# A change to a kernel

A Trainium2 kernel in Tile for eight cores. Each change is traced through the code before it is run; then its result is given, and at the end why.

## The inputs

The reference program's inputs, by name, type and shape, before any split over the cores:

~~~text
L0_attn_x: bfloat16 [8, 512, 128]
L0_ffn_gate_weight: bfloat16 [64, 128]
L0_ffn_e_bias: bfloat16 [64]
L0_ffn_w1: bfloat16 [64, 64, 128]
L0_ffn_w2: bfloat16 [64, 128, 64]
L0_ffn_w3: bfloat16 [64, 64, 128]
L0_ffn_shared_gate: bfloat16 [128, 128]
L0_ffn_shared_up: bfloat16 [128, 128]
L0_ffn_shared_down: bfloat16 [128, 128]
~~~

## The kernel

This version passes the check below.

~~~python
import ml_dtypes
import numpy as np
import concourse.bass as bass
from concourse import mybir
BF = mybir.dt.bfloat16
FP16 = mybir.dt.float16
F32 = mybir.dt.float32
ACT = mybir.ActivationFunctionType
ALU = mybir.AluOpType
AX = mybir.AxisListType
GROUPS = [list(range(8))]
def input_shard_spec():
    a = ("core_a", "core_b", "hbm")
    return {
        "L0_attn_x": (a, None, None),
        "L0_ffn_w1": (a, None, None),
        "L0_ffn_w2": (a, None, None),
        "L0_ffn_w3": (a, None, None),
    }
def kernel(tc, ins, outs):
    nc = tc.nc
    x, gate, ebias = ins["L0_attn_x"], ins["L0_ffn_gate_weight"], ins["L0_ffn_e_bias"]
    w1, w2, w3 = ins["L0_ffn_w1"], ins["L0_ffn_w2"], ins["L0_ffn_w3"]
    sg, su, sd = ins["L0_ffn_shared_gate"], ins["L0_ffn_shared_up"], ins["L0_ffn_shared_down"]
    out = outs[0]
    bf = ml_dtypes.bfloat16
    ident = np.eye(128, dtype=np.float32)
    c = np.arange(896)[None, :]
    ustep = (c - 384 >= np.arange(128)[:, None]).astype(np.float32)
    cb_np = np.concatenate([ustep, np.repeat(np.eye(128)[:, :64], 64, axis=1)], axis=1).astype(bf)
    p = np.arange(128)
    rmask = np.stack([((p % 32) // 8 == r).astype(np.float32) for r in range(4)], axis=1)
    tiny = np.broadcast_to(-(np.arange(64) + 1) * 1e-20, (128, 64)).astype(np.float32)
    hmask = (p[:, None] // 8 == np.arange(16)[None, :]).astype(np.float32)
    ca_np = np.concatenate([ident.astype(bf), np.concatenate([rmask, hmask], axis=1).view(bf)], axis=1)
    cf_np = np.concatenate([tiny, ident], axis=1).astype(np.float32)
    lt_np = (np.arange(8)[None, :] < np.arange(8)[:, None]).astype(np.float32)
    ca_d = nc.inline_tensor(ca_np, name="ca_tab")
    cb_d = nc.inline_tensor(cb_np, name="cb_tab")
    cf_d = nc.inline_tensor(cf_np, name="cf_tab")
    lt_d = nc.inline_tensor(lt_np, name="lt_tab")
    wk_d = nc.dram_tensor("wk_dram", [64, 512], BF)
    from contextlib import ExitStack
    BANK = 2048
    NPE = 0
    with ExitStack() as es:
        cp = es.enter_context(tc.sbuf_pool(name="const", bufs=1))
        wp = es.enter_context(tc.sbuf_pool(name="work", bufs=2))
        pp = es.enter_context(tc.psum_pool(name="pp", bufs=1))
        def ptile(shape, dt, tag, bank, bufs=1):
            return pp.tile(shape, dt, name=tag, tag=tag, offset=bank * BANK, bufs=bufs)
        def rt(shape, dt=F32):
            return ptile(shape, dt, "rt", 6, 2)
        nmh = cp.tile([128, 1], F32, name="nmh")
        nc.gpsimd.memset(nmh[:], -0.5)
        zero = cp.tile([128, 512], BF, name="zero")
        nc.vector.memset(zero[:], 0.0)
        def warm(n, width=512):
            pz = rt([128, 512])
            for _ in range(n):
                nc.tensor.matmul(pz[:, 0:width], zero[:, 0:128], zero[:, 0:width], start=True, stop=True)
        warm(5)
        ca = cp.tile([128, 168], BF, name="ca")
        nc.scalar.dma_start(out=ca[:], in_=ca_d[:, :])
        x_sb = cp.tile([128, 4, 128], BF, name="x_sb")
        nc.sync.dma_start(out=x_sb[:], in_=x[0].rearrange("(k p) d -> p k d", p=128))
        cf = cp.tile([128, 192], F32, name="cf")
        nc.sync.dma_start(out=cf[:], in_=cf_d[:, :])
        idb = ca[:, 0:128]
        rm, hm = ca[:, 128:136].bitcast(F32), ca[:, 136:168].bitcast(F32)
        tiny_t, idf = cf[:, 0:64], cf[:, 64:192]
        graw = cp.tile([64, 128], BF, name="graw")
        nc.sync.dma_start(out=graw[:], in_=gate[:, :])
        w13raw = cp.tile([128, 2, 4, 128], BF, name="w13raw")
        w2raw = cp.tile([128, 8, 64], BF, name="w2raw")
        nc.sync.dma_start(out=w13raw[:, 0], in_=w1.rearrange("e f h -> (e f) h").rearrange("(q p) h -> p q h", p=128))
        nc.sync.dma_start(out=w13raw[:, 1], in_=w3.rearrange("e f h -> (e f) h").rearrange("(q p) h -> p q h", p=128))
        nc.sync.dma_start(out=w2raw[:], in_=w2.rearrange("e h f -> h e f"))
        eb_b = cp.tile([128, 64], BF, name="eb_b")
        nc.sync.dma_start(out=eb_b[:], in_=ebias[:].unsqueeze(0).broadcast_to([128, 64]))
        sraw = cp.tile([128, 3, 128], BF, name="sraw")
        nc.sync.dma_start(out=sraw[:, 0], in_=sg[:, :])
        nc.sync.dma_start(out=sraw[:, 1], in_=su[:, :])
        nc.sync.dma_start(out=sraw[:, 2], in_=sd[:, :])
        cb = cp.tile([128, 896], BF, name="cb")
        nc.sync.dma_start(out=cb[:], in_=cb_d[:, 0:896])
        ust = cb[:, 0:896]
        sel = cp.tile([64, 4096], BF, name="sel")
        nc.sync.dma_start(out=sel[:], in_=cb_d[0:64, 896:4992])
        pid = nc.sync.partition_id()
        lt = cp.tile([64, 8], F32, name="lt")
        nc.sync.dma_start(out=lt[:], in_=lt_d[bass.ds(pid, 1), :].broadcast_to([64, 8]))
        xT = cp.tile([128, 512], BF, name="xT")
        pt = ptile([128, 512], BF, "tt", 4)
        for k in range(4):
            nc.tensor.transpose(pt[:, k * 128 : (k + 1) * 128], x_sb[:, k], idb)
        xm = cp.tile([128, 4, 512], BF, name="xm")
        musum = cp.tile([128, 1], F32, name="musum")
        nc.scalar.activation(xT[:], pt[:], ACT.Copy, accum_out=musum[:])
        nc.vector.tensor_scalar(xm[:, 0], pt[:], rm[:, 0:1], None, ALU.mult)
        warm(2)
        muf = cp.tile([128, 16], F32, name="muf")
        mub = cp.tile([128, 2, 16], BF, name="mub")
        nc.vector.tensor_scalar(muf[:], hm, musum[:], 1.0 / 512, ALU.mult, ALU.mult)
        nc.vector.tensor_copy(mub[:, 0], muf[:])
        nc.vector.tensor_tensor(mub[:, 1], muf[:], mub[:, 0], ALU.subtract)
        V = cp.tile([128, 64, 9], FP16, name="V")
        ck = cp.tile([128, 64], F32, name="ck")
        PE = {mybir.EngineType.PE}
        def prep_values():
            for r in range(1, 4):
                nc.vector.tensor_scalar(xm[:, r], xT[:], rm[:, r : r + 1], None, ALU.mult)
            pkey = rt([128, 4, 16])
            for k in range(4):
                for c in range(2):
                    nc.tensor.matmul(pkey[:, k], xT[:, k * 128 : (k + 1) * 128], mub[:, c], start=(c == 0), stop=(c == 1))
            nc.scalar.activation(ck[:], pkey[:].rearrange("p k h -> p (k h)"), ACT.Exp, scale=-1.0)
            nc.vector.tensor_copy(V[:, :, 8], ck[:])
            nc.vector.tensor_tensor(
                V[:, :, 0:8],
                x_sb[:].rearrange("p k (h d) -> p (k h) d", d=8),
                ck[:].unsqueeze(2).broadcast_to([128, 64, 8]),
                ALU.mult,
            )
        wmine = cp.tile([128, 3, 512], BF, name="wmine")
        wall = cp.tile([128, 8, 3, 512], BF, name="wall")
        sT = cp.tile([128, 3, 128], BF, name="sT")
        gT = cp.tile([128, 64], F32, name="gT")
        ebp = cp.tile([128, 64], F32, name="ebp")
        def prep_weights():
            for m in range(3):
                ptw = rt([128, 512], BF)
                for q in range(4):
                    src = w13raw[:, m, q] if m < 2 else w2raw[:].rearrange("p e f -> p (e f)")[:, q * 128 : (q + 1) * 128]
                    nc.tensor.transpose(ptw[:, q * 128 : (q + 1) * 128], src, idb)
                    if q == 1:
                        yield
                nc.vector.tensor_copy(wmine[:, m], ptw[:])
                yield
            pts = rt([128, 512], BF)
            for m in range(3):
                nc.tensor.transpose(pts[:, m * 128 : (m + 1) * 128], sraw[:, m], idb)
            nc.tensor.transpose(pts[:, 384:448], graw[:], idb[0:64, 0:64])
            yield
            nc.vector.tensor_copy(sT[:], pts[:, 0:384].rearrange("p (a b) -> p a b", a=3))
            nc.vector.tensor_copy(gT[:], pts[:, 384:448])
            nc.vector.tensor_scalar(ebp[:], eb_b[:], 0.5, None, ALU.add)
            yield
            with tc.collective(replica_groups=GROUPS, shared_outs=[wall[:]], sems=1) as cc:
                (recv,) = cc.sems
                cc.remote_dma_broadcast_einops(
                    wall[:].rearrange("p r m f -> p r (m f)"),
                    wmine[:].rearrange("p m f -> p (m f)"),
                    remote_sem=recv,
                    repeat="R p f -> S p R f",
                )
                yield
                cc.wait_inc(recv, 16, acquire=[wall[:]])
            yield
        x1 = cp.tile([128, 4, 128], F32, name="x1")
        x1T = cp.tile([128, 512], BF, name="x1T")
        Msel = cp.tile([128, 4, 64], BF, name="Msel")
        wTs = cp.tile([64, 512], F32, name="wTs")
        estash = cp.tile([128, 6, 16, 128], BF, name="estash")
        stash_ix = {(1, 0): 0, (2, 0): 1, (3, 0): 2, (2, 1): 3, (3, 1): 4, (3, 2): 5}
        def ln_stats(src):
            st = wp.tile([128, 6], F32, name="st")
            nc.vector.bn_stats(st[:], src)
            mv = wp.tile([128, 2], F32, name="mv", bufs=3)
            nc.vector.bn_aggr(mv[:], st[:])
            ve = wp.tile([128, 1], F32, name="ve")
            rs = wp.tile([128, 1], F32, name="rs", bufs=3)
            nc.gpsimd.tensor_scalar(ve[:], mv[:, 1:2], 1.0, 1e-5, ALU.mult, ALU.add)
            nc.gpsimd.tensor_tensor(rs[:], ve[:], nmh[:], ALU.pow)
            return mv, rs
        def layernorm(dst, src):
            mv, rs = ln_stats(src)
            nc.vector.tensor_scalar(dst, src, mv[:, 0:1], rs[:], ALU.subtract, ALU.mult)
        units = []
        for s_, nr in ((0, 1), (1, 1), (2, 2), (3, 4)):
            for r0 in range(0, 4, nr):
                for gp in range(2):
                    units.append((s_, gp, r0, nr))
        def scores(s, gp, r0, nr, fill=0):
            nk = 4 - s
            ps = ptile([128, 2, 512], F32, "S", 0, 2)
            for b in range(fill):
                nc.tensor.matmul(ps[:, b], zero[:, 0:128], zero[:], start=True, stop=True)
            for i in range(nr):
                for jj in range(nk):
                    j = s + jj
                    for b in range(2):
                        g = 2 * gp + b
                        nc.tensor.matmul(
                            ps[:, b, (i * nk + jj) * 128 : (i * nk + jj + 1) * 128],
                            xm[32 * g : 32 * g + 32, r0 + i, j * 128 : (j + 1) * 128],
                            xT[32 * g : 32 * g + 32, s * 128 : (s + 1) * 128],
                            start=True,
                            stop=True,
                        )
            es_t = wp.tile([128, 2, 512], BF, name="es_t", bufs=5)
            nc.scalar.activation(es_t[:, :, 0 : nr * nk * 128], ps[:, :, 0 : nr * nk * 128], ACT.Exp)
            return es_t
        def keep_transposed(s, gp, r0, nr, es_t):
            nk = 4 - s
            if nk == 1:
                return
            ptt = ptile([128, nk - 1, 2, nr, 128], BF, "tt", 4)
            for jj in range(1, nk):
                for b in range(2):
                    for i in range(nr):
                        nc.tensor.transpose(ptt[:, jj - 1, b, i], es_t[:, b, (i * nk + jj) * 128 : (i * nk + jj + 1) * 128], idb)
            i0 = stash_ix[(s + 1, s)]
            h0 = 8 * gp + r0
            dst = estash[:, i0 : i0 + nk - 1, :].rearrange("p c (g r) k -> p c g r k", r=4)[:, :, 2 * gp : 2 * gp + 2, r0 : r0 + nr]
            if nr == 1:
                nc.vector.tensor_copy(dst[:, :, :, 0], ptt[:, :, :, 0])
            else:
                nc.vector.tensor_copy(dst[:, 0], ptt[:, 0])
        def pv(s, gp, r0, nr, es_t, po):
            nk = 4 - s
            for b in range(2):
                for i in range(nr):
                    h = 8 * gp + 4 * b + r0 + i
                    for j in range(4):
                        lhs = (
                            es_t[:, b, (i * nk + j - s) * 128 : (i * nk + j - s + 1) * 128]
                            if j >= s
                            else estash[:, stash_ix[(s, j)], h]
                        )
                        nc.tensor.matmul(po[:, h], lhs, V[:, j * 16 + h], start=(j == 0), stop=(j == 3))
        def route(s, po):
            rc = wp.tile([128, 16], F32, name="rc")
            nc.vector.reciprocal(rc[:], po[:, :, 8])
            att = wp.tile([128, 128], F32, name="att")
            nc.vector.tensor_tensor(
                att[:].rearrange("p (h d) -> p h d", d=8),
                po[:, :, 0:8],
                rc[:].unsqueeze(2).broadcast_to([128, 16, 8]),
                ALU.mult,
            )
            yield 0
            ys = wp.tile([128, 128], F32, name="ys", bufs=3)
            nc.vector.tensor_tensor(ys[:], att[:], x_sb[:, s], ALU.add)
            mv, rs = ln_stats(ys[:])
            yield 1
            nc.vector.tensor_scalar(x1[:, s], ys[:], mv[:, 0:1], rs[:], ALU.subtract, ALU.mult)
            yield 2
            p1 = rt([128, 128])
            nc.tensor.transpose(p1[:], x1[:, s], idf)
            yield 3
            x1Tf = wp.tile([128, 128], F32, name="x1Tf")
            nc.vector.tensor_copy(x1Tf[:], p1[:])
            if s == 3:
                nc.scalar.copy(x1T[:, s * 128 : (s + 1) * 128], p1[:])
            else:
                nc.gpsimd.tensor_copy(x1T[:, s * 128 : (s + 1) * 128], x1Tf[:])
            yield 4
            pl = rt([128, 64])
            nc.tensor.matmul(pl[:], x1Tf[:], gT[:], start=True, stop=True)
            th = wp.tile([128, 64], F32, name="th", bufs=3)
            nc.scalar.activation(th[:], pl[:], ACT.Tanh, scale=0.5)
            sc = wp.tile([128, 64], F32, name="sc", bufs=3)
            nc.gpsimd.tensor_scalar(sc[:], th[:], 0.5, 0.5, ALU.mult, ALU.add)
            yield 5
            sfc = wp.tile([128, 64], F32, name="sfc")
            nc.vector.scalar_tensor_tensor(sfc[:], th[:], 0.5, ebp[:], ALU.mult, ALU.add)
            m8 = wp.tile([128, 8, 8], F32, name="m8")
            for gidx in range(8):
                nc.vector.max(m8[:, gidx], sfc[:, gidx * 8 : (gidx + 1) * 8])
            gs = wp.tile([128, 8], F32, name="gs")
            nc.vector.tensor_tensor(gs[:], m8[:, :, 0], m8[:, :, 1], ALU.add)
            gm = wp.tile([128, 8], F32, name="gm")
            nc.vector.max(gm[:], gs[:])
            yield 6
            tmp = wp.tile([128, 64], F32, name="tmp", bufs=3)
            nc.vector.scalar_tensor_tensor(
                tmp[:].rearrange("p (a b) -> p a b", b=8),
                gs[:].unsqueeze(2).broadcast_to([128, 8, 8]),
                gm[:, 3:4],
                sfc[:].rearrange("p (a b) -> p a b", b=8),
                ALU.is_ge,
                ALU.mult,
            )
            nc.vector.tensor_tensor(tmp[:], tmp[:], tiny_t, ALU.add)
            t8 = wp.tile([128, 8], F32, name="t8", bufs=3)
            nc.vector.max(t8[:], tmp[:])
            nc.vector.tensor_scalar(Msel[:, s], tmp[:], t8[:, 7:8], None, ALU.is_ge)
            yield 7
            wu = wp.tile([128, 64], F32, name="wu", bufs=3)
            den = wp.tile([128, 1], F32, name="den")
            nc.vector.scalar_tensor_tensor(wu[:], tmp[:], t8[:, 7:8], sc[:], ALU.is_ge, ALU.mult, accum_out=den[:])
            nc.vector.tensor_scalar(den[:], den[:], 1e-20, 0.4, ALU.add, ALU.mult)
            nc.vector.reciprocal(den[:], den[:])
            nc.gpsimd.tensor_scalar(wu[:], wu[:], den[:], None, ALU.mult)
            yield 8
            pw = rt([64, 128])
            nc.tensor.transpose(pw[:], wu[:], idf)
            yield 9
            nc.scalar.copy(wTs[:, s * 128 : (s + 1) * 128], pw[:])
            yield 10
        prs = cp.tile([128, 17, 2, 512], BF, name="prs")
        def wtile(j, m):
            return sT[:, m] if j == 32 else wall[:, j // 4, m, (j % 4) * 128 : (j % 4 + 1) * 128]
        def ffn_in(q, t, pool):
            n = (t * 16 + q) % 3
            pgu = ptile([128, 2, 2, 256], F32, "S", 0, 2) if n < 2 else ptile([128, 2, 2, 256], F32, "X", 4)
            tok = slice(256 * t, 256 * t + 256)
            k = 2 if q < 16 else 1
            for m in range(2):
                for i in range(k):
                    nc.tensor.matmul(pgu[:, m, i], wtile(2 * q + i, m), x1T[:, tok], start=True, stop=True)
            sl = wp.tile([128, 2, 256], BF, name="sl", bufs=4)
            nc.scalar.activation(sl[:, 0:k], pgu[:, 0, 0:k], ACT.Silu)
            if q < 16 and pool:
                ub = wp.tile([128, 2, 256], BF, name="ub", bufs=3)
                nc.scalar.copy(ub[:], pgu[:, 1])
                nc.gpsimd.tensor_tensor(prs[:, q, :, tok], ub[:], sl[:], ALU.mult)
            else:
                nc.vector.tensor_tensor(prs[:, q, 0:k, tok], pgu[:, 1, 0:k], sl[:, 0:k], ALU.mult)
        pws = prep_weights()
        R = {}
        plan = {9: [0], 11: [0], 12: [0], 13: [0], 14: [0], 15: [0], 16: [0], 17: [1, 0], 18: [0, 1], 19: [0, 1], 20: [1], 21: [2, 1]}
        mixed = {mybir.EngineType.PE, mybir.EngineType.Activation, mybir.EngineType.DVE, mybir.EngineType.Pool}
        with tc.manual_schedule(engines=mixed):
            ets = {n: scores(*units[n]) for n in range(2)}
            prep_values()
            warm(2)
            po = {}
            for n in range(len(units) + 1):
                if n + 2 < len(units):
                    ets[n + 2] = scores(*units[n + 2], 1 if n + 2 < 20 and n > 13 else 2 if n > 13 else 0)
                if n < 3:
                    warm(1 if n else 2)
                if n < len(units):
                    keep_transposed(*units[n], ets[n])
                if n < 2:
                    warm(1)
                if n > 0:
                    u = units[n - 1]
                    if u[1] == 0 and u[2] == 0:
                        po[u[0]] = ptile([128, 16, 9], F32, "po", 5)
                    pv(*u, ets.pop(n - 1), po[u[0]])
                    if n == len(units) or units[n][0] != u[0]:
                        R[u[0]] = route(u[0], po[u[0]])
                        next(R[u[0]])
                for b in plan.get(n, []):
                    next(R[b])
                if 5 <= n < 14 or n == 21:
                    next(pws)
            nxt = iter([(q, t) for t in range(2) for q in range(17)])
            def ffn(k=1, pool=None):
                for _ in range(k):
                    ffn_in(*next(nxt), pool)
            next(R[3])
            next(R[2])
            next(R[2])
            ffn(1, True)
            next(R[2])
            next(R[1])
            next(R[3])
            next(R[3])
            next(R[2])
            ffn(1, True)
            next(R[1])
            next(R[3])
            next(R[3])
            ffn(2, True)
            next(R[2])
            next(R[2])
            next(R[3])
            next(R[3])
            ffn(1, True)
            pc = rt([64, 512])
            for s in range(4):
                nc.tensor.matmul(pc[:], Msel[:, s], ust[:, 384 - 128 * s : 896 - 128 * s], start=(s == 0), stop=(s == 3))
            cmine = cp.tile([64, 1], F32, name="cmine")
            nc.vector.tensor_copy(cmine[:], pc[:, 511:512])
            call = cp.tile([64, 8, 1], F32, name="call")
            with tc.collective(replica_groups=GROUPS, shared_outs=[call[:]], sems=1) as cc:
                (recv,) = cc.sems
                cc.remote_dma_broadcast_einops(call[:], cmine[:], remote_sem=recv, repeat="R p f -> S p R f")
                for b in (1, 2, 3):
                    next(R[b])
                ffn(1, False)
                for b in (1, 2, 3):
                    next(R[b])
                    next(R[b])
                ffn(1, False)
                cc.wait_inc(recv, 16, acquire=[call[:]])
            ffn(1, False)
        cl = cp.tile([64, 8], F32, name="cl")
        nc.vector.tensor_tensor(cl[:], call[:].rearrange("p r f -> p (r f)"), lt[:], ALU.mult)
        thr = cp.tile([64, 1], F32, name="thr")
        nc.vector.reduce_sum(thr[:], cl[:], axis=AX.X)
        nc.vector.tensor_scalar(thr[:], thr[:], -1.0, 128.5, ALU.mult, ALU.add)
        wk = cp.tile([64, 512], BF, name="wk")
        nc.vector.scalar_tensor_tensor(wk[:], pc[:], thr[:], wTs[:], ALU.is_le, ALU.mult)
        nc.sync.dma_start(out=wk_d[:, :], in_=wk[:])
        wbc = cp.tile([128, 32, 512], BF, name="wbc")
        for t in range(2):
            for q in range(NPE // 2, 16, 5):
                q1 = min(16, q + 5)
                for h in range(2):
                    nc.sync.dma_start(
                        out=wbc[64 * h : 64 * h + 64, 2 * q : 2 * q1, 256 * t : 256 * t + 256],
                        in_=wk_d[4 * q : 4 * q1, 256 * t : 256 * t + 256]
                        .rearrange("(j e) t -> e j t", e=2)[h]
                        .unsqueeze(0)
                        .broadcast_to([64, 2 * (q1 - q), 256]),
                    )
        for q, t in nxt:
            ffn_in(q, t, q % 4 == 1)
        for q in range(NPE // 2):
            pb_ = ptile([128, 2, 512], F32, "S", 0, 2)
            for i in range(2):
                j = 2 * q + i
                nc.tensor.matmul(pb_[:, i], sel[:, j * 128 : (j + 1) * 128], wk[:], start=True, stop=True)
            nc.scalar.copy(wbc[:, 2 * q : 2 * q + 2], pb_[:])
        fin = cp.tile([128, 4, 128], BF, name="fin")
        every = cp.tile([128, 8, 2, 256], BF, name="every")
        for t in range(2):
            pacc = ptile([128, 2, 128], F32, "pacc", 6, 2)
            nc.tensor.matmul(pacc[:].rearrange("p a b -> p (a b)"), zero[:, 0:128], zero[:, 0:256], start=True, stop=False, skip_group_check=True)
            for q in [16] + list(range(16)):
                if q < 16:
                    pw_ = wp.tile([128, 2, 256], BF, name="pwt", bufs=4)
                    eng = nc.gpsimd if q % 4 == 3 else nc.vector
                    eng.tensor_tensor(
                        pw_[:], prs[:, q, :, 256 * t : 256 * t + 256], wbc[:, 2 * q : 2 * q + 2, 256 * t : 256 * t + 256], ALU.mult
                    )
                for i in range(2 if q < 16 else 1):
                    for s in range(2):
                        lhs = pw_[:, i, s * 128 : (s + 1) * 128] if q < 16 else prs[:, 16, 0, 256 * t + s * 128 : 256 * t + (s + 1) * 128]
                        nc.tensor.matmul(pacc[:, s], lhs, wtile(2 * q + i, 2), start=False, stop=(q == 15 and i == 1), skip_group_check=True)
            for s in range(2):
                y2 = wp.tile([128, 128], F32, name="y2")
                nc.vector.tensor_tensor(y2[:], pacc[:, s], x1[:, 2 * t + s], ALU.add)
                layernorm(fin[:, 2 * t + s], y2[:])
            with tc.collective(replica_groups=GROUPS, shared_outs=[every[:, :, t]], sems=1) as cc:
                (recv,) = cc.sems
                cc.remote_dma_broadcast_einops(
                    every[:, :, t],
                    fin[:, 2 * t : 2 * t + 2].rearrange("p a b -> p (a b)"),
                    remote_sem=recv,
                    repeat="R p f -> S p R f",
                )
                cc.wait_inc(recv, 16, acquire=[every[:, :, t]])
            for s in range(2):
                (nc.sync if s == 0 else nc.scalar).dma_start(
                    out=out.rearrange("r (k p) d -> k p r d", p=128)[2 * t + s],
                    in_=every[:, :, t, s * 128 : (s + 1) * 128],
                )
~~~

## The check

Each version is built for the chip and then run in the instruction-level simulator with its race detector on. The run must end, and the outputs must be finite and agree with the reference within bounds. A version can fail by a data race, a semaphore race, a deadlock, NaN or inf, wrong values, a read of memory that it has not written, or a refusal by the build. The simulator fills memory that was never written with NaN and refuses most reads of bytes that still belong to an earlier tile. Tile gives a tile its slot at its first write; tiles of one tag take their slots in the order in which the code first writes them, while other ready work may be reordered; a deadlock over slots is found when the kernel is built. The race detector takes semaphore waits and drains, with what follows from them, as order. Queue order serves between TensorE's matmuls and transposes, except in the row-tile case below; on another engine it does not order a compute instruction's write after an earlier compute instruction's read, whatever the distance. It also counts as data races, when nothing orders them, two engines on one PSUM bank and 32-partition quadrant, reads included; two matmuls from different row tiles of one tiling mode into one bank and quadrant; and two Pool instructions in which different Q7 cores both read or both write the same 16 partitions, the cores being counted from each operand's start partition. A wait on an engine's compute instruction covers its earlier compute instructions. Most reads of SBUF or PSUM bytes last written under another tensor's name are refused, padding included.

## Change 1, to the kernel above

~~~diff
--- before.py
+++ after.py
@@ -50,7 +50,7 @@
         def ptile(shape, dt, tag, bank, bufs=1):
             return pp.tile(shape, dt, name=tag, tag=tag, offset=bank * BANK, bufs=bufs)
         def rt(shape, dt=F32):
-            return ptile(shape, dt, "rt", 6, 2)
+            return ptile(shape, dt, "rt", 7)
         nmh = cp.tile([128, 1], F32, name="nmh")
         nc.gpsimd.memset(nmh[:], -0.5)
         zero = cp.tile([128, 512], BF, name="zero")
@@ -91,7 +91,7 @@
         lt = cp.tile([64, 8], F32, name="lt")
         nc.sync.dma_start(out=lt[:], in_=lt_d[bass.ds(pid, 1), :].broadcast_to([64, 8]))
         xT = cp.tile([128, 512], BF, name="xT")
-        pt = ptile([128, 512], BF, "tt", 4)
+        pt = ptile([128, 512], BF, "tt", 4, 2)
         for k in range(4):
             nc.tensor.transpose(pt[:, k * 128 : (k + 1) * 128], x_sb[:, k], idb)
         xm = cp.tile([128, 4, 512], BF, name="xm")
@@ -205,7 +205,7 @@
             nk = 4 - s
             if nk == 1:
                 return
-            ptt = ptile([128, nk - 1, 2, nr, 128], BF, "tt", 4)
+            ptt = ptile([128, nk - 1, 2, nr, 128], BF, "tt", 4, 2)
             for jj in range(1, nk):
                 for b in range(2):
                     for i in range(nr):
@@ -339,14 +339,14 @@
                 if n > 0:
                     u = units[n - 1]
                     if u[1] == 0 and u[2] == 0:
-                        po[u[0]] = ptile([128, 16, 9], F32, "po", 5)
+                        po[u[0]] = ptile([128, 16, 9], F32, "po", 6)
                     pv(*u, ets.pop(n - 1), po[u[0]])
                     if n == len(units) or units[n][0] != u[0]:
                         R[u[0]] = route(u[0], po[u[0]])
                         next(R[u[0]])
                 for b in plan.get(n, []):
                     next(R[b])
-                if 5 <= n < 14 or n == 21:
+                if 2 <= n < 11 or n == 21:
                     next(pws)
             nxt = iter([(q, t) for t in range(2) for q in range(17)])
             def ffn(k=1, pool=None):
@@ -371,7 +371,7 @@
             next(R[3])
             next(R[3])
             ffn(1, True)
-            pc = rt([64, 512])
+            pc = ptile([64, 512], F32, "pc", 6)
             for s in range(4):
                 nc.tensor.matmul(pc[:], Msel[:, s], ust[:, 384 - 128 * s : 896 - 128 * s], start=(s == 0), stop=(s == 3))
             cmine = cp.tile([64, 1], F32, name="cmine")
~~~

### Trace

1. The hunks in order:
 - `rt`: tag "rt" goes from banks 6 and 7 (two slots) to bank 7 (one slot).
 - `pt`: tag "tt" becomes two slots, banks 4 and 5.
 - `ptt`: the same tag, two slots.
 - `po`: bank 5 to bank 6.
 - `next(pws)`: runs at n = 2..10 and 21 instead of 5..13 and 21.
 - `pc`: leaves "rt" for its own tag "pc", bank 6.

2. Sizes. The largest `ptt` is s=0: 3·2·1·128 bf16 = 1536 bytes; `pt` is 1024. Each fits a 2 KiB bank. `po` is 16·9·4 = 576 bytes; `pc` is 512 fp32 = 2048 bytes, exactly a bank. No new matmul output crosses a bank, which the Trainium skill's PSUM page requires.

3. Shared banks. "X" (4096 bytes at bank 4) covers banks 4 and 5, now both "tt"; the last `ptt` is read before the loop ends, and `ffn` starts after it. `pc` on bank 6 follows `po[3]`, whose readers are the reciprocal and multiply in the first step of `R[3]`. `pacc` on 6 and 7 comes after `wk` reads `pc`. Each older tile's last reader stands earlier in the code, so these orders are consistent.

4. Does "rt" with one slot suffice for `prep_weights`? Units number 8+8+4+2 = 22. Steps of `pws`: n=2 writes half of `ptw` m=0, n=3 finishes and copies it; n=4 and 5 do m=1; n=6 and 7 do m=2; n=8 writes `pts`, n=9 copies it; n=10 broadcasts; n=21 waits. `warm` uses "rt" only through n=2, and at n=2 it precedes `next(pws)`. `R[0]` starts at n=8 (yield 0), and at n=9 reaches yield 1, neither touching "rt". No second "rt" tile appears while a `ptw` or `pts` is open.

5. Routes inside the loop. `p1` is open from yield 3 to yield 4, `pw` from yield 9 to yield 10, `pl` within one step.
 - R[0]: n=11→2, 12→3 (`p1`), 13→4 (read), 14→5 (`pl`), 15→6, 16→7, 17→8, 18→9 (`pw`), 19→10 (read).
 - R[1]: n=16→0, 17→1, 18→2, 19→3 (`p1`, after R[0] reads `pw`, since the plan is [0, 1]), 20→4, 21→5.
 - R[2]: n=20→0, 21→1. R[3]: n=22→0.
 One slot holds through the loop.

6. After the loop, by hand: `next(R[3])`→1; `next(R[2])`→2; `next(R[2])`→3, writes `p1` of R[2]; `ffn`; `next(R[2])`→4, reads it; `next(R[1])`→6; `next(R[3])`→2; `next(R[3])`→3, writes `p1` of R[3]; then `next(R[2])`→5, which runs `pl = rt([128, 64])` and `nc.tensor.matmul(pl[:], x1Tf[:], gT[:], ...)`. Is `p1` of R[3] finished by then? Its readers, `nc.vector.tensor_copy(x1Tf[:], p1[:])` and, for s == 3, `nc.scalar.copy(x1T[...], p1[:])`, come only at R[3]→4, after one `ffn` and R[1]→7. So two "rt" tiles are open at once. Formerly the second took the other bank.

7. Could reordering let the readers go first? The block is `tc.manual_schedule(engines=mixed)` over PE, Activation, DVE and Pool, so code order holds on each. The `pl` matmul must wait for bank 7, held by `p1` of R[3]. The release needs `nc.scalar.copy` on Activation. Ahead of that copy on Activation is `nc.scalar.activation(th[:], pl[:], ACT.Tanh, scale=0.5)` of R[2], which needs the `pl` matmul. The cycle is matmul → release of `p1` → scalar copy → Tanh → matmul. The Trainium skill's PSUM page gives ScalarE a strict FIFO queue, so the copy cannot pass the Tanh. The suspicion runs through to a failure.

8. The remainder: R[3]→5 opens `pl` after `p1` is read; in the collective the paired `next(R[b])` calls write and copy each `pw` together, and `pc` no longer holds a "rt" slot. No other overlap appears.

9. Weighing: the shared banks and the earlier `pws` hold up. The single "rt" slot is needed by two open tiles in a fixed order, with a closed cycle on every schedule. The forecast is a slot deadlock, found while the kernel is built.

Verdict before the run: it deadlocks (chance of passing: 4 in 100).

### Result

The version deadlocked.

~~~text
concourse.bass_interp.DeadlockException: Deadlock detected!
Tile rt_1007 (needed by I-1008, InstMatmult from kernel.py::260) is waiting for a slot of tag 'rt' (without tag= or offset=, a tile's tag is its name) of pool 'pp' (bufs=1); all of that tag's slots are held by rt_1005.
If the tiles on a line above must be live at the same time, raise bufs= for their tag or give some of them another tag.
If tiles on the same bytes must be live at the same time, give one of them other bytes, for example with offset= or a larger ring window.
Core 0, ins I-1010, InstActivation from kernel.py::262 deadlocked waiting for instruction I-1008, InstMatmult from kernel.py::260 to complete in instruction I-1010
Core 0, ins I-1012, InstTensorScalarPtr from kernel.py::264 deadlocked waiting for instruction I-1010, InstActivation from kernel.py::262 to complete in instruction I-1012
Core 0, ins I-1014, InstMatmult from kernel.py::312 deadlocked waiting for instruction I-1008, InstMatmult from kernel.py::260 to start in instruction I-1014
Core 0, ins I-1015, InstMatmult from kernel.py::312 deadlocked waiting for instruction I-1014, InstMatmult from kernel.py::312 to start in instruction I-1015
Core 0, ins I-1016, InstMatmult from kernel.py::312 deadlocked waiting for instruction I-1015, InstMatmult from kernel.py::312 to start in instruction I-1016
Core 0, ins I-1019, InstActivation from kernel.py::314 deadlocked waiting for instruction I-1015, InstMatmul
~~~

## Trying a fix

Steps 6 and 7 found this. Holder `rt_1005` is `p1` of R[3], waiting tile `rt_1007` is `pl` of R[2], I-1008 at line 260 is its matmul and I-1010 at line 262 the Tanh. R[2] must take its fifth step before R[3] opens `p1`.

~~~diff
--- before.py
+++ after.py
@@ -360,6 +360,6 @@
             next(R[1])
             next(R[3])
-            next(R[3])
-            next(R[2])
+            next(R[2])
+            next(R[3])
             ffn(1, True)
             next(R[1])
~~~

`pl` of R[2] is now written and read by its Tanh before R[3] writes `p1`, which is read before `pl` of R[3] opens. The three `pw` tiles in the collective also open and close in turn, so one slot suffices. The swapped step of R[3] only writes `p1`, so the work tiles keep their order. The remaining risk is a fault in the shared banks 4 to 7 that the deadlock hid; by count none appears. Chance of passing: 92 in 100.

The patched version passed the check.

The run confirms that one "rt" slot suffices once the two steps are swapped; it was not run on a chip. The patch cures the fault for the check and keeps all of the change. With the single slot, R[3]'s `p1` transpose now waits for R[2]'s Tanh. "R[2] must take its fifth step" is false: the `next` call that reaches yield 5 is the sixth, and running R[3] to yield 4 before it would also close `p1` first.

## Why change 1 failed

The deciding rule is in the message: a tile whose tag has all its slots held waits for one of them. Under `manual_schedule` code order stands on the engines named, so the read that would free the slot cannot be moved ahead of the wait. The kernel before the change ran these steps in the same order, but with two "rt" slots, banks 6 and 7, so both tiles could be open.

On a chip. The build stops while the instructions are being ordered, so no program exists and nothing reaches a chip.

The trace in hindsight. The forecast was right, and steps 6 and 7 decided it. Step 7 rested on code order holding inside `manual_schedule`; the printed part of the message shows it on TensorE, where I-1014 waits for I-1008 to start, and does not reach the scalar copy. The cited ScalarE queue order was not needed for a stop at build. The patched version keeps the whole change and swaps two calls, so its pass bears out, in the simulator, what steps 3, 4 and 8 say of the shared banks and of the earlier `pws`, though no run tested those hunks alone.

To carry over. When a change lowers a PSUM tag's `bufs` under a manual schedule, walk the interleaved generators in code order and list every point where a tile of that tag is first written while earlier ones, whose last use comes later in the code, hold all its slots. It is a deadlock where, for each of those slots, one of the uses that would free it must itself wait for that write, through its engine's order or through the data.
